# A change to a kernel

A Trainium2 kernel in raw Bass. Each change is traced through the code before it is run; then its result is given, and at the end why.

## The inputs

From the reference program:

~~~python
kernel_name = 'mk_macaron_d2_jaxref_r8_0cad33'
~~~

The reference program's inputs, by name, type and shape:

~~~text
L0_attn_x: float32 [4, 256, 512]
L0_attn_wq: float32 [512, 512]
L0_attn_wk: float32 [512, 128]
L0_attn_wv: float32 [512, 128]
L0_attn_wo: float32 [512, 512]
L0_ffn_gate_w: float32 [8, 512]
L0_ffn_base_w: float32 [512, 512]
L0_ffn_base_b: float32 [512]
L0_ffn_lora_A: float32 [8, 16, 512]
L0_ffn_lora_B: float32 [8, 512, 16]
L1_attn_in_proj_w: float32 [18560, 512]
L1_attn_conv_w: float32 [10240, 1, 4]
L1_attn_conv_b: float32 [10240]
L1_attn_dt_bias: float32 [128]
L1_attn_D: float32 [128]
L1_attn_norm_w: float32 [8192]
L1_attn_out_proj_w: float32 [512, 8192]
L1_ffn_W_gate: float32 [1376, 512]
L1_ffn_W_up: float32 [1376, 512]
L1_ffn_W_down: float32 [512, 1376]
~~~

## The kernel

This version passes the check below. Parts that the changes do not touch are left out, as marked.

~~~python
from contextlib import ExitStack
import numpy as np
import concourse.bass as bass
from concourse import mybir
ALU = mybir.AluOpType
ACT = mybir.ActivationFunctionType
F32 = mybir.dt.float32
F32R = mybir.dt.float32r
BF16 = mybir.dt.bfloat16
AX = mybir.AxisListType
P = 128
B, S, D = 4, 256, 512
KC = D // P
NT = B * S // P
EPS = 1e-5
E, R = 8, 16
W0 = D + E * R + E
HALF0 = W0 // 2
NH, NKV, HD = 32, 8, 16
NQKV = (NH + 2 * NKV) * HD
F = 1376
NF = -(-F // P)
MH, MP, NG, NST = 128, 64, 8, 128
INTER = MH * MP
TPG = INTER // NG // P
GROUP = INTER // NG
SLOTA, RAWA, SLOTB, RAWB = 6, 3, 4, 2
C_ID, C_MASK, C_NEG, C_A, C_IOTA, C_COS, C_SIN = 0, 128, 512, 640, 768, 776, 808
C_POW = 840
C_END = 848
PX, PBC = 7, 5
CP_BC = NG * TPG * PX
CP_DT = CP_BC + NG * 2 * PBC
CP_END = CP_DT + 1
def build(nc, x_in, w0_in, b0_in, lb_in, wqkv_in, wo_in, fa_in, fb_in, ma_in, mb_in, dtw_in, chp_in, cst_in, out,
# ... lines 36 to 38 left out
    def place(name, shape, dt, at=None):
        size = int(np.prod(shape[1:])) * (2 if dt == BF16 else 4)
        where = top[0] if at is None else at
        t = nc.alloc_sbuf_tensor_at(name, shape, dt, offset=where)
        if at is None:
            top[0] += -(-size // 32) * 32
        assert where + size <= nc.sbuf_usable_end, name
        return t
# ... lines 47 to 92 left out
    PS_SLOTS = 3
    pr = place("pr", [P, PS_SLOTS, 2, 4, P], F32)
    wq_at = top[0]
    PT = place("PT", [P, 2, 4, 4, P], F32)
# ... lines 97 to 138 left out
    ps = ctx.enter_context(nc.psum_tensor("ps", [P, 8, 512], F32))
    scrL = nc.dram_tensor("scr_keys", (3, MH, 12, P), BF16, kind="Internal").ap()
    scrR = nc.dram_tensor("scr_queries", (3, MH, 8, P), BF16, kind="Internal").ap()
# ... lines 142 to 144 left out
    def sem(name):
        return ctx.enter_context(nc.semaphore(name))
# ... lines 147 to 181 left out
    m_sqt = sem("m_square")
    m_rstd = sem("m_rstd")
    m_var = sem("m_mean_square")
    m_par = sem("m_params")
    out_s = sem("out_stored")
    XB = [0, 0, 8, 16, 24, 24 + NT * NG]
    A0M = 2 * 2 * NF
    A0G = A0M + 1
    NA_G = 2 + 2 * TPG
    A0F = A0G + NG * NA_G
    B0G = 2 * NF
    B0F = B0G + NG * TPG
    GCH = 2 * NA_G
    XCH = 4 + 2 * TPG
    OB = 2 * NF
    DN = [0, OB + NT * NG * TPG // 2]
    FREE = 2
    block = ctx.enter_context(nc.Block())
    def after_slot_fill(n, ring):
        return 16 * (n // ring + 1)
    @block.sync
    def _(sp):
        xt = x_in.rearrange("b (c p) d -> p (b c) d", p=P)
        sp.dma_start(x[:, 0, :], xt[:, 0, :]).then_inc(x_in_s[0], 16)
        sp.dma_start(cst[:, :], cst_in).then_inc(cst_in_s, 16)
        sp.dma_start(w0raw[:, :, :], w0_in).then_inc(w0_s, 16)
        for t in range(1, NT):
            sp.dma_start(x[:, t, :], xt[:, t, :]).then_inc(x_in_s[t], 16)
# ... lines 210 to 214 left out
        def load_A(n, src):
            slot = n % RAWA
            sp.dma_start(rawA[:, slot, :], src).then_inc(rawA_s[slot], 16)
        def load_B(n, src):
            slot = n % RAWB
            sp.dma_start(rawB[:, slot, :], src).then_inc(rawB_s[slot], 16)
        def swiglu_loads(a0, b0, first):
            if first:
                sp.wait_ge(wres_lo, 3)
                sp.wait_ge(wres_hi, 4)
            for h in range(2):
                for f in range(NF):
                    for u in range(2):
                        n = a0 + (h * NF + f) * 2 + u
                        if n >= RAWA:
                            sp.wait_ge(A_lo, n - RAWA + 1)
                        load_A(n, fa_in[f, u])
                    n = b0 + h * NF + f
                    if n >= RAWB:
                        sp.wait_ge(B_lo, n - RAWB + 1)
                    load_B(n, fb_in[f])
        def mamba_A(i, g):
            n = A0G + i
            sp.wait_ge(A_lo, g * NA_G + n - RAWA + 1)
            load_A(n, ma_in[g * NA_G + i] if isinstance(g, int) else ma_in[bass.ds(g * NA_G + i, 1)].squeeze(0))
        def mamba_B(i, g):
            n = B0G + i
            sp.wait_ge(B_lo, g * TPG + n - RAWB + 1)
            load_B(n, mb_in[g * TPG + i] if isinstance(g, int) else mb_in[bass.ds(g * TPG + i, 1)].squeeze(0))
        def mamba_rows(v, g):
            k = g * TPG + v
            if isinstance(k, int):
                if k > 0:
                    sp.wait_ge(m_seg, 6 * k)
                h = slice(2 * k, 2 * k + 2)
            else:
                sp.wait_ge(m_seg, 6 * k)
                h = bass.ds(2 * k, 2)
            sp.dma_start(rowL[1:6:2, :, :, :], scrL[:, h]).then_inc(m_rows, 16)
            sp.dma_start(rowR[0:5:2, :, :, :], scrR[:, h]).then_inc(m_rows, 16)
        def mamba_step_loads(v, g, last=False):
            if v % 2 == 0 and not (last and v == TPG - 2):
                mamba_B(v + 2, g)
                mamba_B(v + 3, g)
            if v < TPG - 1:
                mamba_rows(v + 1, g)
            elif not last:
                mamba_rows(0, g + 1)
            if v < TPG - 2:
                for i in (2 + 2 * (v + 2), 3 + 2 * (v + 2)):
                    mamba_A(i, g)
            elif v == TPG - 2 and not last:
                for i in range(4):
                    mamba_A(i, g + 1)
            elif v == TPG - 1 and not last:
                for i in (4, 5):
                    mamba_A(i, g + 1)
        if stop >= 4:
            swiglu_loads(0, 0, True)
        if stop >= 5:
            sp.wait_ge(A_lo, A0M - RAWA + 1)
            load_A(A0M, dtw_in)
            for i in range(6):
                mamba_A(i, 0)
            mamba_B(0, 0)
            mamba_B(1, 0)
            sp.wait_ge(m_parts, 6)
            for k in range(3):
# ... lines 283 to 286 left out
            sp.wait_ge(m_rows1, 2)
            mamba_rows(0, 0)
            with sp.Fori(0, NG - 1) as g:
                for v in range(TPG):
# ... lines 291 to 302 left out
    def _(pool):
# ... lines 304 to 306 left out
        def layer_rstd(k, t):
            pool.wait_ge(ln_var, 8 * k + t + 1)
            s = t % 2
            nc.gpsimd.tensor_tensor(brs[:, s:s + 1], brs[:, s:s + 1], cst[:, C_POW:C_POW + 1],
                                    ALU.pow).then_inc(ln_rstd, 1)
        def split_lo(k, lo, raw, hi):
            pool.wait_ge(wres_hi, k + 1)
            nc.gpsimd.tensor_tensor(lo, raw, hi.bitcast(F32), ALU.subtract).then_inc(wres_lo, 1)
        pool.wait_ge(cst_in_s, 16)
        layer_rstd(0, 0)
        layer_rstd(0, 1)
        split_lo(1, lbl[:, :], lb_raw[:, :], lbh[:, :])
        pool.wait_ge(b0_s, 16)
        nc.gpsimd.tensor_scalar(bh[:, :], bh[:, :], 0.5, None, ALU.mult).then_inc(const_b, 1)
        pool.wait_ge(const_b, 1)
        def bias(i, k):
            for t in range(NT):
                if t + 2 < NT:
                    layer_rstd(k, t + 2)
                pool.wait_ge(ln_norm, 8 * k + t + 1)
                nc.gpsimd.tensor_tensor(x[:, t, :], x[:, t, :], bh[:, :], ALU.add).then_inc(l0_bias, 1)
        bias(0, 0)
        split_lo(2, wql[:, :, :], wqraw[:, :, :], wqh[:, :, :])
        split_lo(3, wol[:, :, :], worh[:, :, :], woh[:, :, :])
        if stop >= 2:
            for b in range(B):
                layer_rstd(1, 2 * b)
                layer_rstd(1, 2 * b + 1)
                for s in range(16):
                    n = 16 * b + s
                    nk = 1 + s // 8
                    pool.wait_ge(a_rc, n + 1)
                    sl = pr[:, n % PS_SLOTS, 0:nk, :, :].rearrange("p c j k -> p j c k")
                    r = rc[:, n % 4, :].unsqueeze(2).unsqueeze(3).to_broadcast([P, 4, nk, P])
                    nc.gpsimd.tensor_tensor(sl, sl, r, ALU.mult).then_inc(a_p, 1)
        if stop >= 3:
            layer_rstd(2, 0)
            layer_rstd(2, 1)
            bias(1, 2)
        def lo_A(n, g=0, per=0):
            pool.wait_ge(A_hi, g * per + n + 1)
            slot = n % SLOTA
            nc.gpsimd.tensor_tensor(wAl[:, slot, :], rawA[:, n % RAWA, :], wAh[:, slot, :].bitcast(F32),
                                    ALU.subtract).then_inc(A_lo, 1)
        def lo_B(n, g=0, per=0):
            pool.wait_ge(B_hi, g * per + n + 1)
            slot = n % SLOTB
            nc.gpsimd.tensor_tensor(wBl[:, slot, :], rawB[:, n % RAWB, :], wBh[:, slot, :].bitcast(F32),
                                    ALU.subtract).then_inc(B_lo, 1)
# ... lines 356 to 370 left out
        if stop >= 5:
            for t in range(NT):
                layer_rstd(4, t)
                if 1 <= t <= 6:
                    lo_A(A0M + t - 1)
            lo_B(B0G)
            lo_B(B0G + 1)
            nc.gpsimd.memset(rowL[:, :, :, :], 0.0).then_inc(m_sqt, 1)
            nc.gpsimd.memset(rowR[:, :, :, :], 0.0).then_inc(m_sqt, 1)
            pool.wait_ge(m_sqt, 2)
            nc.gpsimd.memset(rowL[0:6, :, :, :], 1.0).then_inc(m_rows1, 1)
            nc.gpsimd.memset(rowR[0:6, :, :, :], 1.0).then_inc(m_rows1, 1)
            def square(v, g, p):
                pool.wait_ge(m_yg, 2 * (g * TPG + v) + p + 1 + FREE)
                half = slice(512 * p, 512 * p + 512)
                y = gt[:, v % 2, half]
                if v == 0:
                    pool.wait_ge(m_ss, g + FREE)
                    nc.gpsimd.tensor_tensor(sq[:, half], y, y, ALU.mult).then_inc(m_sq, 1)
                else:
                    k = g * 2 * (TPG - 1) + 2 * (v - 1) + p + 1
                    pool.wait_ge(m_sq, 2 * (g * TPG + v) + p + FREE)
                    nc.gpsimd.tensor_tensor(sqt[:, :], y, y, ALU.mult).then_inc(m_sqt, 1)
                    pool.wait_ge(m_sqt, 2 + k)
                    nc.gpsimd.tensor_tensor(sq[:, half], sq[:, half], sqt[:, :], ALU.add).then_inc(m_sq, 1)
            def step(v, g, last=False):
                if v % 2 == 0 and not (last and v == TPG - 2):
                    lo_B(B0G + v + 2, g, TPG)
                    lo_B(B0G + v + 3, g, TPG)
                if v < TPG - 2:
                    tiles = [2 + 2 * (v + 2), 3 + 2 * (v + 2)]
                elif last:
                    tiles = []
                else:
                    tiles = [NA_G + i for i in (range(4) if v == TPG - 2 else (4, 5))]
                for i in tiles[:len(tiles) // 2]:
                    lo_A(A0G + i, g, NA_G)
                square(v, g, 0)
                for i in tiles[len(tiles) // 2:]:
                    lo_A(A0G + i, g, NA_G)
                square(v, g, 1)
                if v == TPG - 1:
                    pool.wait_ge(m_var, g + 1)
                    nc.gpsimd.tensor_tensor(rstd[:, :], ss[:, :], cst[:, C_POW:C_POW + NT],
                                            ALU.pow).then_inc(m_rstd, 1)
            lo_A(A0G + 5)
            pool.sem_inc(m_sq, FREE)
            pool.sem_inc(m_rstd, FREE)
            with pool.Fori(0, NG - 1) as g:
                for v in range(TPG):
                    step(v, g)
            for v in range(TPG):
                step(v, NG - 1, last=True)
        if stop >= 6:
            swiglu(5, A0F, B0F)
    @block.scalar
    def _(act):
        def layer_hi(k, t, bank):
            act.wait_ge(ln_tp, 8 * k + t + 1)
            nc.scalar.activation(xTh[:, :, t * P:(t + 1) * P], ps[:, bank, :].rearrange("p (k t) -> p k t", k=KC),
                                 ACT.Copy).then_inc(ln_hi, 1)
# ... lines 432 to 504 left out
        if stop >= 3:
            experts(1, 2)
        def hi_A(n, g=0, per=0):
            act.wait_ge(rawA_s[n % RAWA], g * (16 * per // RAWA) + after_slot_fill(n, RAWA))
            m = n - SLOTA
            if A0G <= m and n < A0F + SLOTA:
                act.wait_ge(m_in, g * GCH + 2 * (m - A0G) + 2)
            elif m == A0M:
                act.wait_ge(m_dtp, 2)
            elif m >= 0:
                act.wait_ge(f_gu, m + 1 if m < A0M else 4 * NF + m - A0F + 1)
            nc.scalar.activation(wAh[:, n % SLOTA, :], rawA[:, n % RAWA, :], ACT.Copy).then_inc(A_hi, 1)
        def hi_B(n, g=0, per=0):
            act.wait_ge(rawB_s[n % RAWB], g * (16 * per // RAWB) + after_slot_fill(n, RAWB))
            m = n - SLOTB
            if m >= B0F:
                act.wait_ge(m_out, DN[1] + m - B0F + 1)
            elif m >= B0G or per:
                act.wait_ge(m_out, g * (NT * TPG // 2) + OB + NT * ((m - B0G) // 2 + 1))
            elif m >= 0:
                act.wait_ge(m_out, m + 1)
            nc.scalar.activation(wBh[:, n % SLOTB, :], rawB[:, n % RAWB, :], ACT.Copy).then_inc(B_hi, 1)
# ... lines 527 to 553 left out
        if stop >= 5:
# ... lines 555 to 572 left out
            nc.scalar.activation(dts[:, 1, :], dts[:, 2, :], ACT.Ln, bias=1.0).then_inc(m_dts, 1)
            def fetch_params(slot, g):
                if isinstance(g, int):
                    px, pbc = chp[:, g * TPG * PX:(g + 1) * TPG * PX], chp[:, CP_BC + g * 2 * PBC:CP_BC + (g + 1) * 2 * PBC]
                else:
                    px = chp[:, bass.ds(g * (TPG * PX), TPG * PX)]
                    pbc = chp[:, bass.ds(g * (2 * PBC) + CP_BC, 2 * PBC)]
                nc.scalar.copy(gpar[:, slot, 0:TPG * PX], px).then_inc(m_par, 1)
                nc.scalar.copy(gpar[:, slot, TPG * PX:], pbc).then_inc(m_par, 1)
            def param(slot, tile, which):
                at = TPG * PX + tile * PBC + which if tile < 2 else (tile - 2) // 2 * PX + which
                return gpar[:, slot, at:at + 1]
            def conv_index(g, c):
                tile = c // 2
                return g * XCH + (c if tile < 2 else 4 + (tile - 2) // 2 * 2 + c % 2)
            def conv_start(g, c, slot):
                n = conv_index(g, c)
                k = conv_index(0, c)
                act.wait_ge(m_in, g * GCH + c + 1)
                if not (isinstance(g, int) and g == 0 and k < 2):
                    act.wait_ge(m_conv, n - 1)
                nc.scalar.activation(work[:, k % 2, :], ps[:, c % 3, :], ACT.Identity, bias=param(slot, c // 2, 4),
                                     scale=param(slot, c // 2, 3)).then_inc(m_acc, 1)
            def conv_silu(g, c):
                k = conv_index(0, c)
# ... lines 598 to 609 left out
            def gate_silu(g, c):
                v = (c // 2 - 2) // 2
                act.wait_ge(m_in, g * GCH + c + 1)
                if not (isinstance(g, int) and g * TPG + v < 2):
                    act.wait_ge(m_ylo, 2 * (g * TPG + v - 1) + FREE)
                    act.wait_ge(m_sq, 2 * (g * TPG + v - 1) + FREE)
                nc.scalar.activation(gt[:, v % 2, 512 * (c % 2):512 * (c % 2) + 512], ps[:, c % 3, :],
                                     ACT.Silu).then_inc(m_gate, 1)
            def seg_exp(g, v, k):
                n6 = 6 * (g * TPG + v)
                act.wait_ge(m_seg, n6 + k + 1)
                act.wait_ge(m_y, 2 * (g * TPG + v) - 1 + k // 3 + FREE)
                nc.scalar.activation(es[:, k, :], ps[:, 3 + k % 2, :], ACT.Exp).then_inc(m_exp, 1)
            def y_hi(g, v, p):
                k = g * TPG + v
                act.wait_ge(m_yg, 2 * k + p + 1 + FREE)
                act.wait_ge(m_out, g * (NT * TPG // 2) + OB + NT * (v // 2))
                half = slice(512 * p, 512 * p + 512)
                nc.scalar.activation(yTh[:, v % 2, half], gt[:, v % 2, half], ACT.Copy,
                                     scale=param(0, 2 + 2 * v, 6)).then_inc(m_yhi, 1)
            def step(v, g, last=False):
                if v < TPG - 1:
                    gn, todo = g, [4 + 4 * (v + 1) + c for c in range(4)]
                else:
                    gn, todo = g + 1, list(range(8))
                conv = [] if v == TPG - 1 and last else [c for c in todo if c < 4 or (c // 2) % 2 == 0]
                gate = [] if v == TPG - 1 and last else [c for c in todo if c not in conv]
                slot = 0
                if v == 0:
                    act.wait_ge(m_yhi, 2 * g * TPG + FREE)
                    fetch_params(0, g)
                    act.wait_ge(m_par, 4 * (g + 1) + 2)
                elif v == TPG - 1 and not last:
                    slot = 1
                    fetch_params(1, g + 1)
                    act.wait_ge(m_par, 4 * (g + 1) + 4)
                for k in range(6):
                    seg_exp(g, v, k)
                    if k % 2 == 1 and k < 5 and conv:
                        conv_start(gn, conv[k // 2], slot)
                if v % 2 == 0 and not (last and v == TPG - 2):
                    hi_B(B0G + v + 2, g, TPG)
                    hi_B(B0G + v + 3, g, TPG)
                if conv:
                    conv_silu(gn, conv[0])
                    conv_silu(gn, conv[1])
                    for c in range(2, len(conv), 2):
                        conv_start(gn, conv[c], slot)
                        conv_start(gn, conv[c + 1], slot)
                        if c == 2:
                            y_hi(g, v, 0)
                        conv_silu(gn, conv[c])
                        conv_silu(gn, conv[c + 1])
                    gate_silu(gn, gate[0])
                if len(conv) <= 2:
                    y_hi(g, v, 0)
                if conv:
                    gate_silu(gn, gate[1])
                y_hi(g, v, 1)
                if v < TPG - 2:
                    tiles = [2 + 2 * (v + 2), 3 + 2 * (v + 2)]
                elif last:
                    tiles = []
                else:
                    tiles = [NA_G + i for i in (range(4) if v == TPG - 2 else (4, 5))]
                for i in tiles:
                    hi_A(A0G + i, g, NA_G)
                if v == 1:
                    for t in range(NT):
                        act.wait_ge(m_out, g * (NT * TPG // 2) + OB + t + 1)
                        act.wait_ge(x_new, g * NT + XB[4] + t + 1)
                        nc.scalar.activation(oacc[:, t, :], ps[:, 7 - t % 2, :], ACT.Copy).then_inc(m_ocp, 1)
            fetch_params(1, 0)
            act.wait_ge(m_par, 2)
            act.sem_inc(m_par, 2)
            conv_start(0, 0, 1)
            conv_start(0, 1, 1)
            for a in range(2):
                act.wait_ge(m_dtt, a + 1)
# ... lines 689 to 691 left out
            conv_silu(0, 1)
            conv_start(0, 2, 1)
            conv_start(0, 3, 1)
            for a in range(2):
                act.wait_ge(m_cst, a + 1)
# ... lines 697 to 701 left out
            for k in range(3):
# ... lines 703 to 705 left out
                nc.scalar.activation(nparts[:, k, :, :], cparts[:, k, :, :], ACT.Copy, scale=-1.0).then_inc(m_parts, 1)
            hi_A(A0G + 5)
            conv_start(0, 4, 1)
            conv_start(0, 5, 1)
            conv_silu(0, 4)
            conv_silu(0, 5)
            gate_silu(0, 6)
            gate_silu(0, 7)
            act.sem_inc(m_exp, FREE)
            act.sem_inc(m_yhi, FREE)
            with act.Fori(0, NG - 1) as g:
                for v in range(TPG):
                    step(v, g)
            for v in range(TPG):
                step(v, NG - 1, last=True)
        if stop >= 6:
            swiglu(1, 5, A0F, B0F)
    @block.vector
    def _(dve):
        count = [0]
        def link(ins):
            count[0] += 1
            ins.then_inc(dve_step, 1)
            dve.wait_ge(dve_step, count[0])
        def layer_stats(k, t):
            s = t % 2
            if k == 0:
                dve.wait_ge(x_in_s[t], 16)
            else:
                dve.wait_ge(x_new, XB[k] + t + 1)
            link(nc.vector.bn_stats(bst[:, s, :], x[:, t, :]))
            link(nc.vector.bn_aggr(bmv[:, s, :], bst[:, s, :]))
            nc.vector.tensor_scalar(brs[:, s:s + 1], bmv[:, s, 1:2], EPS, None, ALU.add).then_inc(ln_var, 1)
        def layer_norm(k, t):
            s = t % 2
            dve.wait_ge(ln_rstd, 8 * k + t + 1)
            if 8 * k + t >= 2:
                dve.wait_ge(ln_tp, 8 * k + t - 1)
            nc.vector.tensor_scalar(work[:, s, :], x[:, t, :], bmv[:, s, 0:1], brs[:, s:s + 1],
                                    ALU.subtract, ALU.mult).then_inc(ln_norm, 1)
        def layer_lo(k, t, bank):
            dve.wait_ge(ln_hi, 8 * k + t + 1)
            cols = slice(t * P, (t + 1) * P)
            nc.vector.tensor_tensor(xTl[:, :, cols], ps[:, bank, :].rearrange("p (k t) -> p k t", k=KC),
                                    xTh[:, :, cols].bitcast(F32), ALU.subtract).then_inc(ln_lo, 1)
        def layer(k):
            for t in range(NT + 2):
                if t < NT:
                    layer_stats(k, t)
                if 1 <= t <= NT:
                    layer_norm(k, t - 1)
                if t >= 2:
                    layer_lo(k, t - 2, t % 2)
# ... lines 759 to 912 left out
        if stop >= 5:
# ... lines 914 to 918 left out
            def param(g, tile, which):
                if tile < 2:
                    at = CP_BC + tile * PBC + which
                    per = 2 * PBC
                else:
                    at = (tile - 2) // 2 * PX + which
                    per = TPG * PX
                if isinstance(g, int):
                    at = at + g * per
                    return chp[:, at:at + 1]
                return chp[:, bass.ds(g * per + at, 1)]
            def conv_index(g, c):
                tile = c // 2
                return g * XCH + (c if tile < 2 else 4 + (tile - 2) // 2 * 2 + c % 2)
            def taps(g, c):
                n, k = conv_index(g, c), conv_index(0, c)
                acc = work[:, k % 2, :].rearrange("p (b l) -> p b l", b=2)
                src = ps[:, c % 3, :].rearrange("p (b l) -> p b l", b=2)
                for j in range(1, 4):
                    if j == 1:
                        dve.wait_ge(m_acc, n + 1)
                    else:
                        dve.wait_ge(m_tap, 3 * n + j - 1)
                    nc.vector.scalar_tensor_tensor(out=acc[:, :, j:S], in0=src[:, :, 0:S - j],
                                                   scalar=param(g, c // 2, 3 - j), in1=acc[:, :, j:S],
                                                   op0=ALU.mult, op1=ALU.add).then_inc(m_tap, 1)
            def mask_cb(g):
                for b in range(B):
                    dve.wait_ge(m_cb, B * g + b + 1)
                    nc.vector.tensor_tensor(cb0[:, b, :], ps[:, 5, 0:256], cst[:, C_MASK:C_MASK + 256], ALU.mult)
                    nc.vector.tensor_tensor(cb1[:, b, :], ps[:, 5, 256:384], tri, ALU.mult).then_inc(m_cbm, 1)
            def scale_x(g, v, p):
                k = g * TPG + v
                dve.wait_ge(m_tr, 2 * k + p + 1)
                dve.wait_ge(m_y, 2 * k + FREE)
                h = slice(2 * k, 2 * k + 2) if isinstance(g, int) else bass.ds(2 * k, 2)
                nc.vector.tensor_tensor(xdt[:, 4 * p:4 * p + 4, :].rearrange("p t (h d) -> p t h d", h=2),
                                        ps[:, 5, :].rearrange("p (t h d) -> p t h d", t=4, h=2),
                                        dtt[:, 4 * p:4 * p + 4, h].unsqueeze(3).to_broadcast([P, 4, 2, MP]),
                                        ALU.mult).then_inc(m_xdt, 1)
            def decay(g, v, k):
                dve.wait_ge(m_exp, 6 * (g * TPG + v) + k + 1 + FREE)
                b = (0, 1, 0, 2, 3, 2)[k]
                e = es[:, k, :].rearrange("p (h q) -> p h q", h=2)
                w = cb0[:, b, :] if k % 3 < 2 else cb1[:, b:b + 2, :].rearrange("p b q -> p (b q)")
                nc.vector.scalar_tensor_tensor(out=e, in0=e, scalar=1.0, in1=w.unsqueeze(1).to_broadcast([P, 2, 256]),
                                               op0=ALU.min, op1=ALU.mult).then_inc(m_s, 1)
            def finish_y(g, v, p):
                k = 2 * (g * TPG + v) + p
                half = slice(512 * p, 512 * p + 512)
                dve.wait_ge(m_y, k + 1 + FREE)
                nc.vector.scalar_tensor_tensor(out=xc[:, v % 2, half], in0=xc[:, v % 2, half],
                                               scalar=param(g, 2 + 2 * v, 5), in1=ps[:, 6, :], op0=ALU.mult,
                                               op1=ALU.add).then_inc(m_yx, 1)
                dve.wait_ge(m_yx, k + 1 + FREE)
                dve.wait_ge(m_gate, k + 1)
                nc.vector.tensor_tensor(gt[:, v % 2, half], xc[:, v % 2, half], gt[:, v % 2, half],
                                        ALU.mult).then_inc(m_yg, 1)
            def y_lo(g, v, p):
                half = slice(512 * p, 512 * p + 512)
                dve.wait_ge(m_yhi, 2 * (g * TPG + v) + p + 1 + FREE)
                nc.vector.scalar_tensor_tensor(out=yTl[:, v % 2, half], in0=gt[:, v % 2, half],
                                               scalar=param(g, 2 + 2 * v, 6), in1=yTh[:, v % 2, half].bitcast(F32),
                                               op0=ALU.mult, op1=ALU.subtract).then_inc(m_ylo, 1)
            def step(v, g, last=False):
                if v < TPG - 1:
                    gn, todo = g, [4 + 4 * (v + 1) + c for c in range(4)]
                else:
                    gn, todo = g + 1, list(range(8))
                conv = [] if v == TPG - 1 and last else [c for c in todo if c < 4 or (c // 2) % 2 == 0]
                scale_x(g, v, 0)
                decay(g, v, 0)
                decay(g, v, 1)
                if conv:
                    taps(gn, conv[0])
                scale_x(g, v, 1)
                decay(g, v, 2)
                decay(g, v, 3)
                if conv:
                    taps(gn, conv[1])
                decay(g, v, 4)
                decay(g, v, 5)
                finish_y(g, v, 0)
                if len(conv) > 2:
                    taps(gn, conv[2])
                    y_lo(g, v, 0)
                    taps(gn, conv[3])
                    finish_y(g, v, 1)
                    for c in conv[4:]:
                        taps(gn, c)
                else:
                    finish_y(g, v, 1)
                    y_lo(g, v, 0)
                y_lo(g, v, 1)
                if conv and v == TPG - 1:
                    mask_cb(g + 1)
                if v % 2 == 1 and v > 1:
                    for t in range(NT):
                        dve.wait_ge(m_out, g * (NT * TPG // 2) + OB + NT * (v // 2) + t + 1)
                        if v == 3:
                            dve.wait_ge(m_ocp, NT * g + t + 1)
                        else:
                            dve.wait_ge(m_osum, 24 * g + 8 * (v // 2 - 2) + t + 1 + FREE)
                        nc.vector.tensor_tensor(oacc[:, t, :], ps[:, 7 - t % 2, :], oacc[:, t, :],
                                                ALU.add).then_inc(m_osum, 1)
                if v == TPG - 1:
                    dve.wait_ge(m_ss, g + 1 + FREE)
                    nc.vector.tensor_scalar(ss[:, :], ps[:, 5, 0:NT], 1.0 / GROUP, EPS, ALU.mult,
                                            ALU.add).then_inc(m_var, 1)
                    dve.wait_ge(m_rstd, g + 1 + FREE)
                    for t in range(NT):
                        dve.wait_ge(m_osum, 24 * g + 16 + t + 1 + FREE)
                        nc.vector.scalar_tensor_tensor(out=x[:, t, :], in0=oacc[:, t, :], scalar=rstd[:, t:t + 1],
                                                       in1=x[:, t, :], op0=ALU.mult, op1=ALU.add).then_inc(x_new, 1)
# ... lines 1033 to 1046 left out
                dve.wait_ge(m_parts, 2 * k + 1)
                nc.vector.tensor_tensor(csf[:, :, :], csf[:, :, :], cparts[:, k, :, :], ALU.subtract).then_inc(m_dtd, 1)
            taps(0, 4)
            taps(0, 5)
            mask_cb(0)
            dve.sem_inc(m_yg, FREE)
            dve.sem_inc(m_ylo, FREE)
            dve.sem_inc(m_yx, FREE)
            dve.sem_inc(m_osum, FREE)
            with dve.Fori(0, NG - 1) as g:
                for v in range(TPG):
                    step(v, g)
            for v in range(TPG):
                step(v, NG - 1, last=True)
        if stop >= 6:
            swiglu(1, 5)
    @block.tensor
    def _(pe):
        def mm(o, l, r, start, stop_, **kw):
            return nc.tensor.matmul(o, l, r, start=start, stop=stop_, **kw)
        def product(o, lh, ll, rh, rl, start=True, stop_=True, **kw):
            passes = [(a, b) for l, r in ((lh, rh), (lh, rl), (ll, rh)) for a, b in zip(l, r)]
            for n, (a, b) in enumerate(passes):
                last = mm(o, a, b, start and n == 0, stop_ and n == len(passes) - 1, **kw)
            return last
        def layer_transpose(k, t, bank, single):
            pe.wait_ge(ln_norm, 8 * k + t + 1)
            need = 8 * k + t + (0 if single else -1)
            if need >= 1:
                pe.wait_ge(ln_lo, need)
            for kc in range(KC):
                last = nc.tensor.transpose(ps[:, bank, kc * P:(kc + 1) * P], work[:, t % 2, kc * P:(kc + 1) * P], ident)
            last.then_inc(ln_tp, 1)
        def xT(t):
            cols = slice(t * P, (t + 1) * P)
            return [xTh[:, kc, cols] for kc in range(KC)], [xTl[:, kc, cols] for kc in range(KC)]
# ... lines 1083 to 1205 left out
        def wA(n):
            s = n % SLOTA
            v = [w[:, s, :].rearrange("p (k c) -> p k c", k=KC) for w in (wAh, wAl)]
            return [v[0][:, kc, :] for kc in range(KC)], [v[1][:, kc, :] for kc in range(KC)]
# ... lines 1210 to 1244 left out
        if stop >= 5:
# ... lines 1246 to 1255 left out
            def in_chunk(g, c):
                tile, half = c // 2, c % 2
                n = A0G + tile
                if half == 0:
                    pe.wait_ge(A_lo, g * NA_G + n + 1)
                if not (isinstance(g, int) and g == 0 and c < 3):
                    p = c - 3
# ... lines 1263 to 1274 left out
            def chunk(g, c):
                last = in_chunk(g, c)
                last.then_inc(m_in, 1)
            def bc(g):
                pe.wait_ge(m_conv, XCH * g + 4)
                for b in range(B):
                    if b:
                        pe.wait_ge(m_cbm, B * g + b)
                    else:
                        if not (isinstance(g, int) and g == 0):
                            pe.wait_ge(m_xdt, g * (2 * TPG))
                    o = b * S
                    mm(ps[:, 5, 0:256], bT[:, o:o + P], cT[:, o:o + S], True, True)
                    mm(ps[:, 5, 256:384], bT[:, o + P:o + S], cT[:, o + P:o + S], True, True).then_inc(m_cb, 1)
            def transposes(g, v, p):
                k = g * TPG + v
                pe.wait_ge(m_conv, g * XCH + 4 + 2 * v + p + 1)
                if p == 1:
                    pe.wait_ge(m_xdt, 2 * k + 1)
                elif v == 0:
                    pe.wait_ge(m_cbm, B * (g + 1))
                    pe.wait_ge(m_rstd, g + FREE)
                else:
                    pe.wait_ge(m_xdt, 2 * k)
                for t in range(4):
                    cols = slice((4 * p + t) * P, (4 * p + t + 1) * P)
                    last = nc.tensor.transpose(ps[:, 5, t * P:(t + 1) * P], xc[:, v % 2, cols], ident)
                last.then_inc(m_tr, 1)
            def seg(g, v, k):
                n = 6 * (g * TPG + v) + k
                if k == 0:
                    pe.wait_ge(m_rows, 32 * (g * TPG + v + 1))
                pe.wait_ge(m_exp, n - 1 + FREE)
                o = ps[:, 3 + k % 2, :].rearrange("p (h q) -> p h q", h=2)
                for h in range(2):
                    if k % 3 < 2:
                        b = 2 * (k // 3) + k % 3
                        terms = [(3 * b, 2 * b), (3 * b + 2, 2 * b + 1)]
                    else:
                        b = 2 * (k // 3)
                        terms = [(3 * b + 1, 2 * b + 1), (3 * b + 4, 2 * b + 3)]
                    for w, (key, query) in enumerate(terms):
                        diagonal = w == 0 or k % 3 == 2
                        if diagonal:
                            mm(o[:, h, w * P:(w + 1) * P], negb[:, 0, :], identb[:, :], True, False)
                        last = mm(o[:, h, w * P:(w + 1) * P], rowL[:, h, key, :], rowR[:, h, query, :],
                                  not diagonal, True)
                last.then_inc(m_seg, 1)
            def y_products(g, v, p):
                k = 2 * (g * TPG + v) + p
                pe.wait_ge(m_s, 3 * k + 3)
                pe.wait_ge(m_xdt, k + 1)
                pe.wait_ge(m_yx, k + FREE)
                if v % 2 == 0 and p == 0:
                    if v == 2:
                        pe.wait_ge(m_ocp, NT * (g + 1))
                    else:
                        pe.wait_ge(m_osum, 24 * g + 8 * max(v // 2 - 1, 0) + FREE)
                for q in range(2):
                    b = 2 * p + q
                    for h in range(2):
                        rows = slice(MP * h, MP * h + MP)
                        mm(ps[rows, 6, q * S:(q + 1) * S], xdt[:, 2 * b, rows], es[:, 3 * p + q, h * S:(h + 1) * S],
                           True, False, tile_position=(0, MP * h))
                    for h in range(2):
                        rows = slice(MP * h, MP * h + MP)
                        at = h * S + q * P
                        last = mm(ps[rows, 6, q * S + P:(q + 1) * S], xdt[:, 2 * b + 1, rows],
                                  es[:, 3 * p + 2, at:at + P], False, True, tile_position=(0, MP * h))
                last.then_inc(m_y, 1)
            def out_products(g, v):
                pe.wait_ge(B_lo, B0G + g * TPG + v + 1)
                for t in range(NT):
                    if t == 0:
                        pe.wait_ge(m_ylo, 2 * (g * TPG + v) + 1 + FREE)
                        if v == 3:
                            pe.wait_ge(m_ocp, NT * (g + 1))
                        else:
                            pe.wait_ge(m_osum, 24 * g + 8 * max(v // 2 - 1, 0) + FREE)
                    if t == 1:
                        pe.wait_ge(m_yx, 2 * (g * TPG + v) + 2 + FREE)
                    if t == 4:
                        pe.wait_ge(m_ylo, 2 * (g * TPG + v) + 2 + FREE)
                    if t >= 2:
                        if v == 1:
                            pe.wait_ge(m_ocp, NT * g + t - 1)
                        else:
                            pe.wait_ge(m_osum, 24 * g + 8 * (v // 2 - 1) + t - 1 + FREE)
                    cols = slice(t * P, (t + 1) * P)
                    nb = [(B0G + v - 1) % SLOTB, (B0G + v) % SLOTB]
                    last = product(ps[:, 7 - t % 2, :], [yTh[:, q, cols] for q in range(2)],
                                   [yTl[:, q, cols] for q in range(2)], [wBh[:, q, :] for q in nb],
                                   [wBl[:, q, :] for q in nb])
                    last.then_inc(m_out, 1)
            def sum_squares(g):
                pe.wait_ge(m_sq, 2 * TPG * (g + 1) + FREE)
                for t in range(NT):
                    last = mm(ps[:, 5, t:t + 1], sq[:, t * P:(t + 1) * P], ones, True, True)
                last.then_inc(m_ss, 1)
            def step(v, g, last=False):
                if v < TPG - 1:
                    gn, todo = g, [4 + 4 * (v + 1) + c for c in range(4)]
                else:
                    gn, todo = g + 1, list(range(8))
                if v == TPG - 1 and last:
                    todo = []
                todo = list(todo)
                def more(n):
                    for _ in range(min(n, len(todo))):
                        chunk(gn, todo.pop(0))
                seg(g, v, 0)
                seg(g, v, 1)
                transposes(g, v, 0)
                more(1)
                seg(g, v, 2)
                seg(g, v, 3)
                transposes(g, v, 1)
                more(1)
                seg(g, v, 4)
                seg(g, v, 5)
                if v == TPG - 1:
                    more(2)
                y_products(g, v, 0)
                more(1)
                y_products(g, v, 1)
                more(len(todo))
                if v == TPG - 1 and not last:
                    bc(g + 1)
                if v % 2 == 1:
                    out_products(g, v)
                if v == TPG - 1:
                    if last:
                        pe.wait_ge(m_xdt, 2 * TPG * (g + 1))
                    else:
                        pe.wait_ge(m_cbm, B * (g + 2))
                    sum_squares(g)
            for c in range(3):
                chunk(0, c)
# ... lines 1413 to 1421 left out
                for t in range(4):
                    last = mm(ps[:, 4 + a, t * P:(t + 1) * P], dA[:, 4 * a + t, :], tri, True, True)
                last.then_inc(m_cst, 1)
            for c in range(4, 8):
                chunk(0, c)
            pe.wait_ge(m_csf, 2)
            bc(0)
            pe.sem_inc(m_y, FREE)
            pe.sem_inc(m_ss, FREE)
            with pe.Fori(0, NG - 1) as g:
                for v in range(TPG):
                    step(v, g)
            for v in range(TPG):
                step(v, NG - 1, last=True)
        if stop >= 6:
            swiglu(1, 5, A0F, B0F)
    ctx.close()
def constants():
    c = np.zeros((P, C_END), np.float32)
# ... lines 1441 to 1458 left out
def kernel(**inputs):
# ... lines 1460 to 1465 left out
    def slabs(w, width):
        k, n = w.shape
        return c(w.reshape(k // P, P, n // width, width).transpose(2, 1, 0, 3))
# ... lines 1469 to 1477 left out
    def padded(w):
        return _np.concatenate([w, _np.zeros((NF * P - F, D), w.dtype)], 0)
# ... lines 1480 to 1482 left out
    tiles = INTER // P
# ... lines 1484 to 1493 left out
    conv = _np.concatenate([cw, cbias], 2)
# ... lines 1495 to 1507 left out
    args = [nc.dram_tensor(k, v.shape, _mybir.dt.from_np(v.dtype), kind="ExternalInput").ap()
            for k, v in arrays.items()]
    out = nc.dram_tensor("x_out", (B, S, D), F32, kind="ExternalOutput").ap()
# ... lines 1511 to 1514 left out
~~~

## The check

Each version is built for the chip and then run in the instruction-level simulator with its race detector on. The run must end, and the outputs must be finite and agree with the reference within bounds. A version can fail by a data race, a semaphore race, a deadlock, NaN or inf, wrong values, a read of memory that it has not written, or a refusal by the build. The simulator fills memory that was never written with NaN and refuses most reads of bytes that still belong to an earlier tile.

## Change 1, to the kernel above

~~~diff
--- before.py
+++ after.py
@@ -197,6 +197,11 @@
     DN = [0, OB + NT * NG * TPG // 2]
     FREE = 2
     block = ctx.enter_context(nc.Block())
+    def following(v, g, last, part):
+        if v < TPG - 1:
+            part(v + 1, g)
+        elif not last:
+            part(0, g + 1)
     def after_slot_fill(n, ring):
         return 16 * (n // ring + 1)
     @block.sync
@@ -253,13 +258,6 @@
             sp.dma_start(rowL[1:6:2, :, :, :], scrL[:, h]).then_inc(m_rows, 16)
             sp.dma_start(rowR[0:5:2, :, :, :], scrR[:, h]).then_inc(m_rows, 16)
         def mamba_step_loads(v, g, last=False):
-            if v % 2 == 0 and not (last and v == TPG - 2):
-                mamba_B(v + 2, g)
-                mamba_B(v + 3, g)
-            if v < TPG - 1:
-                mamba_rows(v + 1, g)
-            elif not last:
-                mamba_rows(0, g + 1)
             if v < TPG - 2:
                 for i in (2 + 2 * (v + 2), 3 + 2 * (v + 2)):
                     mamba_A(i, g)
@@ -269,6 +267,10 @@
             elif v == TPG - 1 and not last:
                 for i in (4, 5):
                     mamba_A(i, g + 1)
+            if v % 2 == 0 and not (last and v == TPG - 2):
+                mamba_B(v + 2, g)
+                mamba_B(v + 3, g)
+            following(v, g, last, mamba_rows)
         if stop >= 4:
             swiglu_loads(0, 0, True)
         if stop >= 5:
@@ -394,27 +396,26 @@
                     pool.wait_ge(m_sqt, 2 + k)
                     nc.gpsimd.tensor_tensor(sq[:, half], sq[:, half], sqt[:, :], ALU.add).then_inc(m_sq, 1)
             def step(v, g, last=False):
-                if v % 2 == 0 and not (last and v == TPG - 2):
-                    lo_B(B0G + v + 2, g, TPG)
-                    lo_B(B0G + v + 3, g, TPG)
                 if v < TPG - 2:
                     tiles = [2 + 2 * (v + 2), 3 + 2 * (v + 2)]
                 elif last:
                     tiles = []
                 else:
                     tiles = [NA_G + i for i in (range(4) if v == TPG - 2 else (4, 5))]
-                for i in tiles[:len(tiles) // 2]:
+                for i in tiles:
                     lo_A(A0G + i, g, NA_G)
+                if v % 2 == 0 and not (last and v == TPG - 2):
+                    lo_B(B0G + v + 2, g, TPG)
+                    lo_B(B0G + v + 3, g, TPG)
                 square(v, g, 0)
-                for i in tiles[len(tiles) // 2:]:
-                    lo_A(A0G + i, g, NA_G)
                 square(v, g, 1)
                 if v == TPG - 1:
-                    pool.wait_ge(m_var, g + 1)
+                    pool.wait_ge(m_var, g + 1 + FREE)
                     nc.gpsimd.tensor_tensor(rstd[:, :], ss[:, :], cst[:, C_POW:C_POW + NT],
                                             ALU.pow).then_inc(m_rstd, 1)
             lo_A(A0G + 5)
             pool.sem_inc(m_sq, FREE)
+            pool.sem_inc(m_var, FREE)
             pool.sem_inc(m_rstd, FREE)
             with pool.Fori(0, NG - 1) as g:
                 for v in range(TPG):
@@ -643,10 +644,24 @@
                     slot = 1
                     fetch_params(1, g + 1)
                     act.wait_ge(m_par, 4 * (g + 1) + 4)
-                for k in range(6):
-                    seg_exp(g, v, k)
-                    if k % 2 == 1 and k < 5 and conv:
-                        conv_start(gn, conv[k // 2], slot)
+                if v < TPG - 2:
+                    tiles = [2 + 2 * (v + 2), 3 + 2 * (v + 2)]
+                elif last:
+                    tiles = []
+                else:
+                    tiles = [NA_G + i for i in (range(4) if v == TPG - 2 else (4, 5))]
+                for i in tiles[:len(tiles) // 2]:
+                    hi_A(A0G + i, g, NA_G)
+                if conv:
+                    conv_start(gn, conv[0], slot)
+                seg_exp(g, v, 2)
+                seg_exp(g, v, 3)
+                for i in tiles[len(tiles) // 2:]:
+                    hi_A(A0G + i, g, NA_G)
+                if conv:
+                    conv_start(gn, conv[1], slot)
+                seg_exp(g, v, 4)
+                seg_exp(g, v, 5)
                 if v % 2 == 0 and not (last and v == TPG - 2):
                     hi_B(B0G + v + 2, g, TPG)
                     hi_B(B0G + v + 3, g, TPG)
@@ -663,17 +678,10 @@
                     gate_silu(gn, gate[0])
                 if len(conv) <= 2:
                     y_hi(g, v, 0)
+                y_hi(g, v, 1)
                 if conv:
                     gate_silu(gn, gate[1])
-                y_hi(g, v, 1)
-                if v < TPG - 2:
-                    tiles = [2 + 2 * (v + 2), 3 + 2 * (v + 2)]
-                elif last:
-                    tiles = []
-                else:
-                    tiles = [NA_G + i for i in (range(4) if v == TPG - 2 else (4, 5))]
-                for i in tiles:
-                    hi_A(A0G + i, g, NA_G)
+                following(v, g, last, lambda v, g: [seg_exp(g, v, k) for k in range(2)])
                 if v == 1:
                     for t in range(NT):
                         act.wait_ge(m_out, g * (NT * TPG // 2) + OB + t + 1)
@@ -713,6 +721,8 @@
             gate_silu(0, 7)
             act.sem_inc(m_exp, FREE)
             act.sem_inc(m_yhi, FREE)
+            seg_exp(0, 0, 0)
+            seg_exp(0, 0, 1)
             with act.Fori(0, NG - 1) as g:
                 for v in range(TPG):
                     step(v, g)
@@ -986,9 +996,8 @@
                 else:
                     gn, todo = g + 1, list(range(8))
                 conv = [] if v == TPG - 1 and last else [c for c in todo if c < 4 or (c // 2) % 2 == 0]
-                scale_x(g, v, 0)
-                decay(g, v, 0)
-                decay(g, v, 1)
+                if v == 0:
+                    scale_x(g, v, 0)
                 if conv:
                     taps(gn, conv[0])
                 scale_x(g, v, 1)
@@ -1012,8 +1021,14 @@
                 y_lo(g, v, 1)
                 if conv and v == TPG - 1:
                     mask_cb(g + 1)
-                if v % 2 == 1 and v > 1:
+                if v < TPG - 1:
+                    scale_x(g, v + 1, 0)
+                if not (v % 2 == 1 and v > 1):
+                    following(v, g, last, lambda v, g: [decay(g, v, k) for k in range(2)])
+                else:
                     for t in range(NT):
+                        if t in (2, 3):
+                            following(v, g, last, lambda v, g: decay(g, v, t - 2))
                         dve.wait_ge(m_out, g * (NT * TPG // 2) + OB + NT * (v // 2) + t + 1)
                         if v == 3:
                             dve.wait_ge(m_ocp, NT * g + t + 1)
@@ -1053,6 +1068,8 @@
             dve.sem_inc(m_ylo, FREE)
             dve.sem_inc(m_yx, FREE)
             dve.sem_inc(m_osum, FREE)
+            decay(0, 0, 0)
+            decay(0, 0, 1)
             with dve.Fori(0, NG - 1) as g:
                 for v in range(TPG):
                     step(v, g)
@@ -1293,7 +1310,7 @@
                     pe.wait_ge(m_xdt, 2 * k + 1)
                 elif v == 0:
                     pe.wait_ge(m_cbm, B * (g + 1))
-                    pe.wait_ge(m_rstd, g + FREE)
+                    pe.wait_ge(m_var, g + FREE)
                 else:
                     pe.wait_ge(m_xdt, 2 * k)
                 for t in range(4):
@@ -1382,10 +1399,9 @@
                 def more(n):
                     for _ in range(min(n, len(todo))):
                         chunk(gn, todo.pop(0))
-                seg(g, v, 0)
-                seg(g, v, 1)
-                transposes(g, v, 0)
                 more(1)
+                if v == 0:
+                    transposes(g, v, 0)
                 seg(g, v, 2)
                 seg(g, v, 3)
                 transposes(g, v, 1)
@@ -1398,8 +1414,11 @@
                 more(1)
                 y_products(g, v, 1)
                 more(len(todo))
-                if v == TPG - 1 and not last:
+                if v < TPG - 1:
+                    transposes(g, v + 1, 0)
+                elif not last:
                     bc(g + 1)
+                following(v, g, last, lambda v, g: [seg(g, v, k) for k in range(2)])
                 if v % 2 == 1:
                     out_products(g, v)
                 if v == TPG - 1:
@@ -1428,6 +1447,8 @@
             bc(0)
             pe.sem_inc(m_y, FREE)
             pe.sem_inc(m_ss, FREE)
+            seg(0, 0, 0)
+            seg(0, 0, 1)
             with pe.Fori(0, NG - 1) as g:
                 for v in range(TPG):
                     step(v, g)
~~~

### Trace

1. The hunks, in the diff's order.
 - `following` is a new Python helper: it calls a part for v+1, or for (0, g+1) unless last.
 - SP `mamba_step_loads`: A loads now precede B loads and rows. Semaphores A_lo, B_lo, m_seg, m_rows, rawA_s, rawB_s.
 - Pool `step`: all `lo_A`, then `lo_B`, then both squares. The m_var wait gains FREE, and `pool.sem_inc(m_var, FREE)` is added.
 - ACT `step`: `hi_A` moves early and `conv_start` moves. `seg_exp` 0 and 1 of the next tile go to the end, with a prologue copy. `y_hi(1)` goes before `gate_silu(gate[1])`.
 - DVE `step`: `scale_x(v+1, 0)` and decays 0, 1 of the next tile go to the end or into the osum loop at t = 2, 3. A prologue has decay 0, 1.
 - PE: `transposes(v+1, 0)` and seg 0, 1 go to the step's end, with a prologue seg. `transposes` at v == 0 waits m_var instead of m_rstd. Banks 3, 4, 5.

2. Constants: TPG = 8192/8/128 = 8, NA_G = 18, GCH = 36, XCH = 20, NT = 8.

3. SP order. For v < 6, step v loads tiles 6+2v and 7+2v; each waits for `lo_A` of n-3. At v = 0, tile 7 needs lo of tile 4, made in Pool step 7 before its squares. At v = 6, tiles n..n+3 are loaded, and n+3 needs lo(n), the first item of Pool step 6. That needs ACT `hi_A(n)`, now near the start of ACT step 6, and Pool step 5's squares. Could rows(7), now behind these loads, block something they need? PE needs rows(7) only for seg(7,0) at the end of PE step 6, while hi(n), lo(n) and `square(5)` need only PE work up to that point. B loads at v wait lo of v and v+1, made in Pool step v-2. No cycle.

4. ACT `hi_A`. `m = n - 6`, wait `m_in >= 36g + 2(m-A0G) + 2`. At v = 0 the values are 2 and 4, at v = 6 they are 26 to 32, at v = 7 they are 34 and 36. Chunks complete before PE step v number 8+4v: 8, 32 and 36. Each wait is met by earlier PE steps. The second half at v = 6 follows `seg_exp(2)`, `seg_exp(3)`; PE reaches those segs after one chunk of tile 16, whose lo was made in Pool step 5. Pool now waits for all four before its squares, which need finish_y of step 6. ACT's hi of n+3 needs SP's load, and that needs only lo(n). This closes.

5. PE seg pipeline. Order remains n = 0, 1, 2, and so on. `pe.wait_ge(m_exp, n - 1 + FREE)` holds banks 3 and 4 until exp n-2 has read. First trips: n = 0 waits 1, n = 1 waits 2. `act.sem_inc(m_exp, FREE)` stands before the prologue `seg_exp(0, 0, 0)`, so both are met. seg(v+1, 0) waits rows: 32(K+2), where K = 8g+v. SP's rows(v+1) wait `m_seg >= 6(K+1)`, filled by PE step v's seg 5, already issued. The rows are overwritten only after their readers.

6. Early `seg_exp(v+1, 0..1)` overwrites es[0], es[1] of tile v. The wait is m_y >= 2(K+1) - 1 + 0 + FREE, meaning y_products(v, 0) has completed. That product reads es 0, 1, 2, while p = 1 reads 3, 4, 5. DVE's in-place decay precedes it through m_s. For the prologue the wait is 1, met by PE's `sem_inc(m_y, FREE)`.

7. Early decay against the masks. Previously decay(g, 0, 0) followed scale_x, whose m_tr implied `m_cbm >= 4(g+1)`. Now decay(g+1, 0, 0) is issued two osum operations after `mask_cb(g+1)`, on the same engine, and the Trainium skill (VectorE page) states that DRAIN does not make a same-engine read-after-write safe. Is there another order? Decay waits m_exp, which waits m_seg, and seg(g+1, 0, 0) follows `bc(g + 1)` on PE. That bc waits `m_cbm >= 4(g+1) + b` for b = 1..3, so masks for b = 0, 1, 2 are complete. Decay k = 0, 1 reads cb0[:, 0] and cb0[:, 1] only. Decay 3 reads cb0 of b = 2 and decay 5 reads cb1 of b = 2 and 3. Both come after scale_x(0, 0), whose m_tr carries all four masks. The prologue has the same chain through `bc(0)`. The lost order is not needed.

8. Bank 5. Sequence in PE step v < 7: transposes(v, 1), then transposes(v+1, 0). The latter waits `m_xdt >= 2(K+1)`, scale_x(v, 1) done. The former waits 2K+1, scale_x(v, 0), which DVE now runs at the end of step v-1 (or first at v = 0). At v = 7, bc(g+1) waits m_xdt 16(g+1); sum_squares waits all masks, or all xdt when last. Then transposes(g+1, 0, 0) waits `m_var >= g+1+FREE`. DVE's m_var increment is on the `ss` operation that reads bank 5, columns 0:8, so that read has finished. m_rstd was a later event and protected only Pool's `ss` read and rstd. DVE itself waits m_rstd before it can rewrite `ss`, and Pool rewrites rstd only behind its own m_var wait.

9. m_var with two incrementing engines. Pool adds 2; DVE adds 1 per group. At g = 0 PE waits 2. Could DVE's increment stand in for Pool's? DVE's first needs m_ss >= 3, from sum_squares(0), which PE issues after this very wait. Value 3 therefore needs both contributions in that order. Pool's first wait is 0+1+2 = 3, and at g = 7 it is 10. Counts agree, and PE's g = 7 wait is 9.

10. xdt. scale_x(v+1, 0) writes half 0 and waits m_y >= 2(K+1)+FREE, i.e. y_products(v, 1) done. PE issues that before transposes(v+1, 0), which produces m_tr. Its m_conv wait, 20g+4+2(v+1)+1, comes from ACT's first conv_silu of step v, ahead of y_hi; PE has not yet blocked on out_products. The waits inside conv_silu and in_chunk are partly left out, so no finding rests on them.

11. ACT y_hi(1) before gate[1]. y_hi(v, 1) needs m_yg of (v, 1): finish_y, y_products(v, 1), and gates made one step before. PE's only chunk before y_products(v, 1) that uses a gate bank is gate0, in the bank of the preceding step's gate[1], already read. At v = 7 chunk 7 follows y_products(7, 1), so y_hi cannot be waiting on it. gt slots v%2 and (v+1)%2 differ. No cycle.

12. The DVE osum loop at v = 7. At t = 2 it waits exp(g+1, 0, 0). ACT reaches it after gate_silu(7), PE chunk 7 and seg(g+1, 0, 0). These precede out_products on PE; bc's masks precede the loop on DVE. While DVE waits, the PE work up to that seg needs only osum values DVE has issued. At v = 1 ACT does seg_exp(2, 0..1) before its oacc copies; seg(2, ·) precedes out_products(1). At v = 3 the same form holds, and the last step at g = 7 calls nothing. The m_s order 0..5 per tile is preserved.

13. Conv path. conv[0] and conv[1] still start once each. `conv_start` needs `more(1)`, which now leads PE's step. At v = 0 DVE first takes scale_x(0, 0), whose transposes come right after that chunk and wait on m_var of the previous group, which DVE has already issued. Params slots are fetched before use.

14. Weighing: no fault was found. The riskiest accesses are decay(g+1, 0, 0..1) reading cb0 without m_tr, closed by bc's `pe.wait_ge(m_cbm, B * g + b)`, and the bank-5 handover at group start, closed by `pe.wait_ge(m_var, g + FREE)`. The residual risk lies in the unprinted waits. The forecast is a pass.

Verdict before the run: it passes the check (chance of passing: 84 in 100).

### Result

The version passed the check.

## Why change 1 passed

A near version deadlocked:

~~~text
DeadlockException: Deadlock detected!
simulate(): machine quiescent with 18 timeline(s) still parked — deadlock:
  Core 0: SP waits for PE, PE waits for ACT, ACT waits for SP.
  The program has branches, so an instruction said to be still to come may never run.
  Core 0: SP is stuck at I-16199 (FusedRegOps, just before kernel.py:258): m_seg (Sem188) is 4 and must be >= 6. PE I-12059 (Matmult, kernel.py:1086) adds 1 on each pass of its loop, and PE is stuck in that loop at I-12103; 93 more instructions would add to it.
  Core 0: PE is stuck at I-12103 (Matmult, kernel.py:1086): m_exp (Sem189) is 4 and must be >= 5. ACT I-3089 (Activation, kernel.py:626) would
~~~

From that version to this one:

~~~diff
--- before.py
+++ after.py
@@ -259,11 +259,4 @@
             sp.dma_start(rowR[0:5:2, :, :, :], scrR[:, h]).then_inc(m_rows, 16)
         def mamba_step_loads(v, g, last=False):
-            if v % 2 == 0 and not (last and v == TPG - 2):
-                mamba_B(v + 2, g)
-                mamba_B(v + 3, g)
-            if v < TPG - 1:
-                mamba_rows(v + 1, g)
-            elif not last:
-                mamba_rows(0, g + 1)
             if v < TPG - 2:
                 for i in (2 + 2 * (v + 2), 3 + 2 * (v + 2)):
@@ -275,4 +268,8 @@
                 for i in (4, 5):
                     mamba_A(i, g + 1)
+            if v % 2 == 0 and not (last and v == TPG - 2):
+                mamba_B(v + 2, g)
+                mamba_B(v + 3, g)
+            following(v, g, last, mamba_rows)
         if stop >= 4:
             swiglu_loads(0, 0, True)
~~~

The version holds because `mamba_step_loads` issues the A tile loads before `following(v, g, last, mamba_rows)`. ACT's `step` now runs `hi_A` on the first half of `tiles` before `seg_exp(g, v, 2)`, and `hi_A` waits `rawA_s`, which only SP's `load_A` raises.

The near version kept `mamba_rows(v + 1, g)` ahead of `mamba_A`. Rows of tile 1 wait `m_seg` at 6k = 6, and the message shows 4: segs 0 to 3 of tile 0 are done. PE stands at seg n = 4, which waits `m_exp` at n - 1 + FREE = 5. The message shows 4, that is FREE 2 plus exps 0 and 1. The missing exp 2 stands behind `hi_A(A0G + 6)`, whose tile SP had not loaded because it was waiting at the rows. The message names the ring SP, PE, ACT, SP; that ACT's exact stop is this `hi_A` is likely, read from the code.

In the passing order, the loads of tiles 6 and 7 in group 0 wait only `A_lo` of tiles 3 and 4. Both splits are issued before the loop, so the ring is cut. The rule comes from the code: each engine meets its waits in program order. The old order was safe beforehand because `hi_A` came after all six `seg_exp`.

On a chip. No chip run of this version is shown, and a pass in the simulator leaves that open.

The trace in hindsight. The forecast was right. Step 3 decided it, but only in part: it tested rows queued behind loads ("Could rows(7), now behind these loads, block") and found no cycle. It never named `hi_A`'s wait on `rawA_s` ahead of `seg_exp(g, v, 2)`, or that rows in front of the loads would deadlock. Step 4 recounted the `m_in` waits of `hi_A` and named its need for a load only at v = 6 ("ACT's hi of n+3 needs SP's load"). It did not look at that need at v = 0, where the near version stops.

Step 11 is false in "only chunk before y_products(v, 1) that uses a gate bank is gate0". At v = 0, conv[1] is chunk 9, bank 0, last held by chunk 6, a gate. That gate was also issued a step earlier, so the conclusion stands.

Steps 10 and 11 touch waits in `conv_silu` and `in_chunk`, left out. The pass settles those doubts for the simulator only.

To carry over. When a change moves a consumer of DMA-loaded tiles earlier on one engine, check that the loading queue does not issue those loads behind a wait that needs work now placed after the consumer.
